# A change to a kernel

A Trainium2 kernel in Tile for eight cores. Each change is traced through the code before it is run; then its result is given, and at the end why.

## The inputs

From the reference program:

~~~python
kernel_name = 'mk_macaron_d1_jaxref_r8_3406a5'
~~~

The reference program's inputs, by name, type and shape, before any split over the cores:

~~~text
L0_attn_x: bfloat16 [4, 512, 128]
L0_attn_Wq: bfloat16 [128, 1024]
L0_attn_Wk: bfloat16 [128, 1024]
L0_attn_Wv: bfloat16 [128, 1024]
L0_attn_Wo: bfloat16 [1024, 128]
L0_ffn_router_w: bfloat16 [128, 8]
L0_ffn_w1: bfloat16 [8, 128, 128]
L0_ffn_w2: bfloat16 [8, 128, 128]
L0_ffn_shared_gate_up: bfloat16 [128, 256]
L0_ffn_shared_down: bfloat16 [128, 128]
L0_ffn_shared_gate_w: bfloat16 [128, 1]
~~~

## The kernel

This version passes the check below.

~~~python
from contextlib import contextmanager
import concourse.bass as bass
import concourse.tile as tile
from concourse import mybir
from concourse.masks import make_identity
F32 = mybir.dt.float32
BF = mybir.dt.bfloat16
H = mybir.dt.float16
ALU = mybir.AluOpType
ACT = mybir.ActivationFunctionType
AX = mybir.AxisListType
BIG = 1.0e30
ORDER = """
pA.6.@m pA.0.@ST eA.6.#0 pQ.0.@ST eA.0.#1 pQ.2.@o eQ.0.#0 pV.0.1.@m eQ.2.#1 pA.2.@ST eV.0.1.#0 S.0.1.@S S.1.0.@S eA.2.#0 pB.0.@ST red.0.1
pQ.4.@m eB.0.#0 pV.3.0.@o eQ.4.#0 pV.2.0.@ST red.1.0 S.0.2.@S eV.3.0.#0 S.0.0.@S red.0.2 eV.2.0.#0 pB.1.@o pA.4.@ST red.0.0 eB.1.#0 pB.4.@m
eA.4.#0 S.1.3.@S S.1.1.@S eB.4.#0 red.1.3 pV.0.0.@ST pV.2.1.@ST red.1.1 eV.0.0.#0 S.5.3.@S eV.2.1.#0 pB.2.@o red.5.3 S.0.3.@S eB.2.#0
qk.0.0.@ST red.0.3 S.1.2.@S pQ.6.@o red.1.2 pV.1.1.@m eQ.6.#0 S.2.1.@S mmax.0 mmax.1 S.3.2.@S eV.1.1.#0 maxes.0 red.2.1 gneg.0.#1 pV.1.0.@o
dd.0 pV.3.1.@m red.3.2 S.2.3.@S alpha.0 eV.1.0.#0 qk.0.1.@ST maxes.1 red.2.3 S.2.2.@S gneg.1.#1 eV.3.1.#0 dd.1 gtr.0.@o red.2.2 S.3.3.@S
gev.0.#0 alpha.1 gtr.1.@m red.3.3 S.2.0.@S gev.1.#0 bias.0.0 red.2.0 S.5.2.@S pexp.0.0 bias.0.1 red.5.2 S.3.0.@S pB.6.@o pexp.0.1 red.3.0
S.3.1.@S qk.1.1.@ST maxes.2 red.3.1 S.5.0.@S eB.6.#0 gneg.2.#1 qk.1.0.@ST dd.2 bias.1.1 red.5.0 S.4.0.@S pexp.1.1 bias.1.0 maxes.3 red.4.0
S.4.3.@S gneg.3.#1 dd.3 rsum.0.0.@o.h1 red.4.3 pexp.1.0 S.7.2.@S gtr.3.@m red.7.2 rsum.0.1 gtr.2.@ST S.5.1.@S gev.2.#0 lscan.0 qk.2.0.@ST
lnl.0 red.5.1 S.4.1.@S bias.2.0 qk.2.1.@ST esub.0.#0 red.4.1 pexp.2.0 S.4.2.@S bias.2.1 red.4.2 S.6.0.@S gev.3.#0 qk.3.0.@ST wscan.0
pexp.2.1 maxes.4 S.6.3.@S red.6.0 gneg.4.#1 bias.3.0 dd.4 gtr.4.@m red.6.3 wexp.0 rsum.2.0.@o.h2 alpha.2 rsum.2.1 pexp.3.0 wbc.0.#0 gev.4.#1
S.6.1.@S S.7.0.@S lscan.2 maxes.5 qk.4.0.@ST red.6.1 gneg.5.#1 alpha.4 bias.4.0 lnl.2 dd.5 wtr.0.@o red.7.0 pexp.4.0 esub.2.#1 gtr.5.@m
qk.4.1.@ST wmul.0.0.#1 bias.4.1 gev.5.#0 S.6.2.@S S.7.3.@S pexp.4.1 qk.3.1.@ST bias.3.1 red.6.2 rsum.1.0.@m.h0 rsum.1.1 pexp.3.1 wscan.2
qk.5.0.@ST red.7.3 S.7.1.@S bias.5.0 wexp.2 wmul.0.1.#1 lscan.1 alpha.3 red.7.1 rsum.3.0.@o.h2 lnl.1 wbc.2.#0 pexp.5.0 rsum.3.1
rsum.4.0.@ST.h0 maxes.6 esub.1.#1 maxes.7 rsum.4.1 lscan.3 gneg.6.#1 wtr.2.@m gneg.7.#0 wscan.1 dd.6 lscan.4 gtr.7.@o wexp.1 gtr.6.@ST
wmul.2.0.#0 lnl.3 qk.5.1.@ST wbc.1.#0 gev.6.#0 bias.5.1 alpha.6 gev.7.#1 lnl.4 qk.6.1.@ST wmul.2.1.#0 pexp.5.1 bias.6.1 wtr.1.@o esub.4.#0
esub.3.#0 wscan.4 pv.2.@m wscan.3 alpha.5 wmul.1.0.#0 wexp.4 wexp.3 pexp.6.1 wbc.4.#0 qk.7.0.@ST oev.2.#1 bias.7.0 wbc.3.#0 wmul.1.1.#0
wtr.4.@m pexp.7.0 dd.7 qk.6.0.@ST wmul.4.0.#1 bias.6.0 wtr.3.@o pexp.6.0 qk.7.1.@ST bias.7.1 wmul.4.1.#1 wmul.3.0.#0 alpha.7 rsum.5.0.@m.h1
pexp.7.1 rsum.5.1 rsum.6.0.@ST.h0 lscan.5 rsum.6.1 wmul.3.1.#0 rsum.7.0.@m.h1 lnl.5 rsum.7.1 esub.5.#0 lscan.6 pv.1.@ST wscan.5 lscan.7
lnl.6 wexp.5 lnl.7 esub.6.#0 pv.4.@m wbc.5.#1 esub.7.#1 wscan.6 wscan.7 wexp.6 wtr.5.@o oev.4.#1 oev.1.#0 wbc.6.#0 pv.3.@ST wexp.7
wmul.5.0.#1 wbc.7.#0 wtr.6.@m oev.3.#0 pv.0.@ST wmul.5.1.#1 wmul.6.0.#1 pv.5.@ST oev.0.#0 wtr.7.@o oev.5.#0 wo.0.0.@S wo.4.0 wo.0.1.@S
wmul.6.1.#1 wmul.7.0 wo.4.1 wo.5.1 wo.3.0 wo.2.1 wo.5.0 wo.1.0 wo.2.0 pv.6.@m wmul.7.1 pv7.0.@ST oev.6.#0 pv7.1.@ST oev7.0.#1 wo.6.0 wo.7.0
oev7.1.#0 wo.6.1 wo.3.1 wo.1.1 wo.7.1
"""
def input_shard_spec():
    return {"L0_attn_x": (("core_a", "core_b"), None, None)}
def kernel(tc, ins, outs):
    nc = tc.nc
    out = outs[0]
    x_d = ins["L0_attn_x"]
    with (
        tc.tile_pool(name="const", bufs=1) as cp,
        tc.tile_pool(name="work", bufs=2) as wp,
        tc.tile_pool(name="psum", bufs=1, space=bass.MemoryType.PSUM) as pp,
    ):
        pid = nc.partition_id()
        half = pid & 1
        partner = (pid & 6) + (1 - half)
        x_sb = cp.tile([128, 4, 128], BF, name="x_sb")
        nc.sync.dma_start(out=x_sb[:], in_=x_d[0].rearrange("(p t) d -> p t d", p=128))
        rw = cp.tile([128, 9], BF, name="rw")
        nc.scalar.dma_start(out=rw[:, 0:8], in_=ins["L0_ffn_router_w"][:, :])
        nc.scalar.dma_start(out=rw[:, 8:9], in_=ins["L0_ffn_shared_gate_w"][:, :])
        w1 = cp.tile([128, 8, 128], BF, name="w1")
        nc.sync.dma_start(out=w1[:], in_=ins["L0_ffn_w1"].rearrange("e d f -> d e f"))
        sgu = cp.tile([128, 256], BF, name="sgu")
        nc.sync.dma_start(out=sgu[:], in_=ins["L0_ffn_shared_gate_up"][:, :])
        w2 = cp.tile([128, 8, 128], BF, name="w2")
        nc.sync.dma_start(out=w2[:], in_=ins["L0_ffn_w2"].rearrange("e f d -> f e d"))
        sd = cp.tile([128, 128], BF, name="sd")
        nc.sync.dma_start(out=sd[:], in_=ins["L0_ffn_shared_down"][:, :])
        wq = cp.tile([128, 1024], BF, name="wq")
        nc.sync.dma_start(out=wq[:], in_=ins["L0_attn_Wq"][:, :])
        wk = cp.tile([128, 1024], BF, name="wk")
        nc.sync.dma_start(out=wk[:], in_=ins["L0_attn_Wk"][:, :])
        wv = cp.tile([128, 1024], BF, name="wv")
        nc.sync.dma_start(out=wv[:], in_=ins["L0_attn_Wv"][:, :])
        wo = cp.tile([128, 8, 128], BF, name="wo")
        nc.sync.dma_start(out=wo[:], in_=ins["L0_attn_Wo"].rearrange("(p r) n -> r p n", r=128))
        nc.scalar.preload_act_table_set("natural_log_exp_and_others")
        ident = cp.tile([128, 128], H, name="ident")
        make_identity(nc, ident[:])
        indP = cp.tile([128, 8, 16], H, name="indP")
        nc.gpsimd.memset(indP[:], 0.0)
        for r0 in (0, 64):
            nc.gpsimd.tensor_copy(indP[r0:r0 + 8], ident[r0:r0 + 8, r0:r0 + 8].unsqueeze(2).to_broadcast([8, 8, 16]))
        NG = 32
        rst = cp.tile([128, NG], F32, name="rst")
        nc.vector.memset(rst[:], 0.0)
        nc.vector.memset(rst[:].rearrange("p (a j) -> p a j", j=8)[:, :, 0:1], -BIG)
        gna = cp.tile([128, 8, 2, 2, 64], H, name="gna")
        nc.gpsimd.memset(gna[:].bitcast(F32), 0.0)
        dda = cp.tile([128, 8, 2, 4, 8], F32, name="dda")
        nc.gpsimd.memset(dda[:, :, 0], -BIG)
        nc.gpsimd.memset(dda[:, :, 1], 0.0)
        gns = [gna[:, k] for k in range(8)]
        dds = [dda[:, k] for k in range(8)]
        msk = cp.tile([128, NG], F32, name="msk")
        nc.gpsimd.memset(msk[:], 1.0)
        nc.gpsimd.memset(msk[:].rearrange("p (a j) -> p a j", j=8)[:, :, 7:8], 0.0)
        last = {}
        region = [0, False]
        placed = {}
        def after(a, b):
            if region[1] and placed.get(id(b)) == region[0]:
                return
            tc.add_manual_dep(a.ins, b.ins.name, mybir.DependencyInfo(mybir.DependencyClass.NoSync, mybir.DependencyReason.DATA), reason="order")
        def place(i):
            placed[id(i)] = region[0] if region[1] else -1
            return i
        @contextmanager
        def in_order():
            region[0] += 1
            with tc.manual_schedule():
                region[1] = True
                yield
                region[1] = False
        def load_set(name):
            i = place(nc.scalar.preload_act_table_set(name))
            if "act" in last:
                after(i, last["act"])
            last["set"] = i
        def act(*a, **k):
            i = place(nc.scalar.activation(*a, **k))
            if "set" in last:
                after(i, last["set"])
            last["act"] = i
            return i
        def layernorm(xin, nm, produce=None):
            st = [wp.tile([128, 6], F32, name=f"st_{nm}", bufs=6) for _ in range(2)]
            one = nm != "c"
            mvb, lvb, rsb = ([wp.tile([128, 2, n], F32, name=f"{v}_{nm}", bufs=6) for _ in range(2)] for v, n in (("mv", 2), ("lv", 1), ("rs", 1)))
            mv, lv, rs = ([v[0 if one else t][:, t] for t in range(2)] for v in (mvb, lvb, rsb))
            xn = [wp.tile([128, 128], H, name=f"xn_{nm}", bufs=6) for _ in range(2)]
            xc = [wp.tile([128, 128], F32, name=f"xc_{nm}", bufs=6) for _ in range(2)]
            if produce is not None:
                for t in range(2):
                    produce(t)
            for t in range(2):
                nc.vector.bn_stats(out=st[t][:], in_=xin[t])
                if not one:
                    nc.vector.bn_aggr(out=mv[t], in_=st[t][:])
                    act(lv[t], mv[t][:, 1:2], ACT.Ln, bias=eps[:, 0:1])
                    act(rs[t], lv[t], ACT.Exp, scale=-0.5)
            if one:
                for t in range(2):
                    nc.vector.bn_aggr(out=mv[t], in_=st[t][:])
                act(lvb[0][:], mvb[0][:, :, 1:2], ACT.Ln, bias=eps[:, 0:1])
                act(rsb[0][:], lvb[0][:], ACT.Exp, scale=-0.5)
            if nm != "b":
                load_set("silu_and_others")
            for t in range(2):
                nc.vector.tensor_scalar(out=xc[t][:], in0=xin[t], scalar1=mv[t][:, 0:1], scalar2=None, op0=ALU.subtract)
            for t in range(2):
                nc.vector.tensor_scalar(out=xn[t][:], in0=xc[t][:], scalar1=rs[t], scalar2=None, op0=ALU.mult)
            if nm == "c":
                for t in range(2):
                    nc.gpsimd.tensor_scalar(out=x2[:, t], in0=xc[t][:], scalar1=mv[t][:, 0:1], scalar2=None, op0=ALU.add)
            xnT = wp.tile([128, 256], H, name=f"xnT_{nm}")
            ps = [pp.tile([128, 128], H, name=f"tp_{nm}", tag=tag) for tag in "mo"]
            for t in range(2):
                tr = nc.tensor.transpose(ps[t][:], xn[t][:], ident[:])
            if nm == "a":
                warmers(1, 256, "S", tr)
            for t in range(2):
                nc.vector.tensor_copy(xnT[:, t * 128:(t + 1) * 128], ps[t][:])
            return xnT
        def ffn(xnT, xin, xout, nm):
            mm = nc.tensor.matmul
            lgp = pp.tile([128, 2, 9], F32, name=f"lg_{nm}", tag="m")
            for t in range(2):
                mm(lgp[:, t, :], lhsT=xnT[:, t * 128:(t + 1) * 128], rhs=rw[:], start=True, stop=True)
            hs = [pp.tile([128, 256], F32, name=f"hs_{nm}", tag="S", bufs=2) for _ in range(2)]
            for k in range(2):
                mm(hs[k][:], lhsT=sgu[:, k * 128:(k + 1) * 128], rhs=xnT[:], start=True, stop=True)
            hh = {0: pp.tile([128, 2, 256], F32, name=f"h0_{nm}", tag="o")[:]}
            hh[4] = pp.tile([128, 2, 256], F32, name=f"h4_{nm}", tag="ST", bufs=2)[:]
            h26 = pp.tile([128, 4, 256], F32, name=f"h2_{nm}", tag="ST", bufs=2)
            hh[2], hh[6] = h26[:, 0:2], h26[:, 2:4]
            def up(e):
                for k in range(2):
                    mm(hh[e][:, k, :], lhsT=w1[:, e + k, :], rhs=xnT[:], start=True, stop=True)
            for e in (0, 2, 6, 4):
                up(e)
            ss = {e: wp.tile([128, 2, 256], H, name=f"ss_{nm}{e}") for e in (0, 2, 4)}
            ss[6], ss[7] = (wp.tile([128, 1, 256], H, name=f"ss_{nm}{e}") for e in (6, 7))
            sg = wp.tile([128, 256], H, name=f"sg_{nm}")
            act(sg[:], hs[0][:], ACT.Silu)
            m8 = wp.tile([128, 2, 8], F32, name=f"m8_{nm}")
            for t in range(2):
                nc.vector.max(out=m8[:, t, :], in_=lgp[:, t, 0:8])
            ex = wp.tile([128, 2, 9], F32, name=f"ex_{nm}")
            nc.vector.tensor_copy(ex[:, :, 8:9], lgp[:, :, 8:9])
            nc.vector.tensor_tensor(out=ex[:, :, 0:8], in0=m8[:], in1=m8[:, :, 0:1].to_broadcast([128, 2, 8]), op=ALU.subtract)
            th = wp.tile([128, 2, 9], F32, name=f"th_{nm}")
            act(th[:], ex[:], ACT.Tanh, scale=0.5)
            tk = wp.tile([128, 2, 2, 8], F32, name=f"tk_{nm}")
            nc.vector.tensor_tensor(out=tk[:], in0=lgp[:, :, 0:8].unsqueeze(2).to_broadcast([128, 2, 2, 8]), in1=m8[:, :, 0:2].unsqueeze(3).to_broadcast([128, 2, 2, 8]), op=ALU.is_ge)
            sg2 = wp.tile([128, 2, 8], F32, name=f"sg2_{nm}")
            nc.vector.scalar_tensor_tensor(out=sg2[:], in0=tk[:, :, 0], scalar=-2.0, in1=tk[:, :, 1], op0=ALU.mult, op1=ALU.add)
            cw = [wp.tile([128, 8], H, name=f"cw_{nm}{t}") for t in range(2)]
            for t in range(2):
                nc.vector.scalar_tensor_tensor(out=cw[t][:], in0=sg2[:, t, :], scalar=th[:, t, 1:2], in1=tk[:, t, 1], op0=ALU.mult, op1=ALU.add)
            pl = nc.gpsimd
            dn = wp.tile([128, 2, 8], F32, name=f"dn_{nm}")
            pl.tensor_scalar(out=dn[:], in0=th[:, :, 0:8], scalar1=-1.0, scalar2=1.0, op0=ALU.mult, op1=ALU.add)
            up1 = wp.tile([128, 2, 8], F32, name=f"up1_{nm}")
            pl.tensor_scalar(out=up1[:], in0=th[:, :, 0:8], scalar1=2.0, scalar2=2.0, op0=ALU.mult, op1=ALU.add)
            rd = wp.tile([128, 2, 8], F32, name=f"rd_{nm}")
            act(ss[0][:], hh[0], ACT.Silu)
            act(ss[2][:], hh[2], ACT.Silu)
            act(ss[4][:], hh[4], ACT.Silu)
            for e in (6, 7):
                act(ss[e][:], hh[6][:, e - 6:e - 5], ACT.Silu)
            su = wp.tile([128, 1, 256], H, name=f"su_{nm}")
            hcs = {8: su}
            nc.vector.tensor_tensor(out=su[:, 0], in0=sg[:], in1=hs[1][:], op=ALU.mult)
            nc.vector.reciprocal(rd[:], dn[:])
            sw = wp.tile([128, 2, 1], F32, name=f"sw_{nm}")
            pl.tensor_scalar(out=sw[:], in0=th[:, :, 8:9], scalar1=0.25, scalar2=0.25, op0=ALU.mult, op1=ALU.add)
            pl.tensor_tensor(out=up1[:], in0=up1[:], in1=rd[:], op=ALU.mult)
            for w in (4, 2, 1):
                pl.tensor_tensor(out=up1[:, :, 0:w], in0=up1[:, :, 0:w], in1=up1[:, :, w:2 * w], op=ALU.add)
            den = wp.tile([128, 2, 1], F32, name=f"den_{nm}")
            pl.tensor_tensor(out=den[:], in0=up1[:, :, 0:1], in1=dn[:, :, 1:2], op=ALU.mult)
            def bcast(e, n, cb):
                for t in range(2):
                    for k in range(n):
                        nc.tensor.transpose(cb[:, k, t * 128:(t + 1) * 128], cw[t][:, e + k:e + k + 1].to_broadcast([128, 128]), ident[:])
            def weigh(e, n, cb):
                hcs[e] = wp.tile([128, n, 256], H, name=f"hc_{nm}{e}")
                nc.vector.tensor_tensor(out=hcs[e][:], in0=ss[e][:], in1=cb, op=ALU.mult)
            def down(e, n, acc):
                for k in range(n):
                    for t in range(2):
                        w = w2[:, e + k, :] if e < 8 else sd[:]
                        last["down"] = mm(acc[:, t, :], lhsT=hcs[e][:, k, t * 128:(t + 1) * 128], rhs=w, start=(e + k in (0, 8) and t == 0), stop=(e + k in (7, 8)), skip_group_check=True)
            def cbt(tag, bufs):
                return pp.tile([128, 2, 256], H, name=f"cb_{nm}", tag=tag, bufs=bufs)
            tmp = [wp.tile([128, 128], F32, name=f"tmp_{nm}{t}") for t in range(2)]
            cb0 = cbt("m", 1)
            bcast(0, 2, cb0)
            cb1 = cbt("S", 2)
            bcast(2, 2, cb1)
            weigh(0, 2, cb0[:])
            cb2 = cbt("S", 2)
            bcast(4, 2, cb2)
            weigh(2, 2, cb1[:])
            cb3 = cbt("o", 1)
            bcast(6, 2, cb3)
            ys = pp.tile([128, 2, 128], F32, name=f"ys_{nm}", tag="ST", bufs=2)
            for t in range(2):
                mm(ys[:, t], lhsT=su[:, 0, t * 128:(t + 1) * 128], rhs=sd[:], start=(t == 0), stop=(t == 1), skip_group_check=True)
            nc.scalar.activation(tmp[1][:], ys[:, 1], ACT.Copy, scale=sw[:, 1, :])
            if nm == "a":
                load_set("natural_log_exp_and_others")
            pl.tensor_tensor(out=tmp[1][:], in0=tmp[1][:], in1=xin[:, 1, :], op=ALU.add)
            y = pp.tile([128, 2, 128], F32, name=f"y_{nm}", tag="m")
            down(0, 2, y)
            weigh(4, 2, cb2[:])
            down(2, 2, y)
            weigh(6, 1, cb3[:, 0:1])
            weigh(7, 1, cb3[:, 1:2])
            down(4, 2, y)
            rec = wp.tile([128, 2], F32, name=f"rec_{nm}")
            nc.vector.reciprocal(rec[:], den[:, :, 0])
            down(6, 1, y)
            down(7, 1, y)
            nc.vector.scalar_tensor_tensor(out=tmp[0][:], in0=ys[:, 0], scalar=sw[:, 0, :], in1=xin[:, 0, :], op0=ALU.mult, op1=ALU.add)
            def finish(t):
                nc.vector.scalar_tensor_tensor(out=xout[:, t, :], in0=y[:, t, :], scalar=rec[:, t:t + 1], in1=tmp[t][:], op0=ALU.mult, op1=ALU.add)
            return finish
        eps = cp.tile([128, 1], F32, name="eps")
        nc.vector.memset(eps[:], 1e-5)
        idx = cp.tile([128, 4], H, name="idx")
        warm = cp.tile([128, 512], H, name="warm")
        nc.vector.memset(warm[:].bitcast(F32), 0.0)
        nc.vector.tensor_copy(idx[:, 0:1], warm[:, bass.ds(half, 1)])
        def warmers(n, w, tag, dep):
            for _ in range(n):
                wps = pp.tile([128, 512], F32, name="wps", tag=tag, bufs=2)
                w_i = nc.tensor.matmul(wps[:, 0:w], lhsT=warm[:, 0:128], rhs=warm[:, 0:w], start=True, stop=True)
                if dep is not None:
                    after(w_i, dep)
        wps = pp.tile([128, 512], F32, name="wps", tag="S", bufs=2)
        nc.tensor.matmul(wps[:, 0:256], lhsT=warm[:, 0:128], rhs=warm[:, bass.ds(half * 256, 256)], start=True, stop=True)
        warmers(4, 512, "S", None)
        warmers(1, 256, "S", None)
        xo = x_sb[:, bass.ds(half * 2, 2), :]
        xnT = layernorm([xo[:, t, :] for t in range(2)], "a")
        x1 = cp.tile([128, 2, 128], F32, name="x1")
        with in_order():
            finish1 = ffn(xnT, xo, x1, "a")
            warmers(12, 256, "S", None)
            x2T = layernorm([x1[:, t, :] for t in range(2)], "b", finish1)
        ind8 = cp.tile([128, 8], H, name="ind8")
        ind8f = cp.tile([128, 8], F32, name="ind8f")
        nc.vector.tensor_reduce(out=ind8f[:], in_=ident[:].rearrange("p (j i) -> p j i", i=16), axis=AX.X, op=ALU.add)
        nc.vector.tensor_copy(ind8[:], ind8f[:])
        x1p = cp.tile([128, 2, 2, 128], BF, name="x1p")
        nc.gpsimd.tensor_copy(x1p[:, 0], x1[:])
        nc.gpsimd.tensor_tensor(out=x1p[:, 1], in0=x1[:], in1=x1p[:, 0], op=ALU.subtract)
        xall = cp.tile([128, 8, 256], H, name="xall")
        with tc.collective(replica_groups=[list(range(8))], shared_outs=[xall[:]], sems=1) as cc:
            (recv,) = cc.sems
            inc = cc.remote_dma_broadcast_einops(xall[:], x2T[:], remote_sem=recv, repeat="R p f -> S p R f")
            cc.wait_inc(recv, inc, acquire=[xall[:]])
        QT = cp.tile([128, 8, 256], H, name="QT")
        KT = cp.tile([128, 8, 512], H, name="KT")
        V = cp.tile([128, 4, 16, 64], H, name="V")
        oT = cp.tile([128, 8, 256], H, name="oT")
        vec, sca, pool = nc.vector, nc.scalar, nc.gpsimd
        SPLIT = 2
        ts = {}
        BUFS = {"S": 2, "ST": 2, "m": 1, "o": 1}
        GROUP = {0: 1, 1: 1, 2: 2, 4: 2, 6: 2}
        def ptile(key, shape, dt, tag):
            if tag == "ST":
                big = pp.tile([128, 1024 if dt == F32 else 2048], dt, name="st", tag="ST", bufs=2)
                n = 1
                for d in shape[1:]:
                    n *= d
                t = big[:, 0:n]
                ts["big", key] = big
                if len(shape) == 3:
                    t = t.rearrange("p (a b) -> p a b", a=shape[1])
                elif len(shape) == 4:
                    t = t.rearrange("p (a b c) -> p a b c", a=shape[1], b=shape[2])
            else:
                t = pp.tile(shape, dt, name=f"ps_{tag}", tag=tag, bufs=BUFS[tag])[:]
            ts[key] = t
            return t
        def wtile(key, shape, dt, bufs=8):
            ts[key] = wp.tile(shape, dt, name=f"w_{key[0]}", bufs=bufs)
            return ts[key]
        def evac(out, in_, alt, scale=None):
            if alt:
                if scale is None:
                    vec.tensor_copy(out, in_)
                else:
                    vec.tensor_scalar(out=out, in0=in_, scalar1=scale, scalar2=None, op0=ALU.mult)
            elif scale is None:
                sca.copy(out, in_)
            else:
                sca.activation(out, in_, ACT.Copy, scale=scale)
        theirs = xall[:].rearrange("p r f -> p (r f)")
        def proj2(out, w, p, n, rhs):
            for i in range(n):
                nc.tensor.matmul(out[:, i, :], lhsT=w[:, (p + i) * 128:(p + i + 1) * 128], rhs=rhs, start=True, stop=True)
        def o_pA(p, _, tag, alt, heat):
            proj2(ptile(("A", p), [128, 2, 256], F32, tag), wk, p, 2, x2T[:])
        def o_eA(p, _, tag, alt, heat):
            evac(KT[:, p:p + 2, 0:256], ts["A", p], alt)
        def o_pB(p, _, tag, alt, heat):
            proj2(ptile(("B", p), [128, GROUP[p], 256], F32, tag), wk, p, GROUP[p], theirs[:, bass.ds(partner * 256, 256)])
        def o_eB(p, _, tag, alt, heat):
            evac(KT[:, p:p + GROUP[p], 256:512], ts["B", p], alt)
        def o_pQ(p, _, tag, alt, heat):
            proj2(ptile(("Q", p), [128, 2, 256], F32, tag), wq, p, 2, x2T[:])
        def o_eQ(p, _, tag, alt, heat):
            evac(QT[:, p:p + 2, :], ts["Q", p], alt, 0.125)
        def o_pV(kt, a, tag, alt, heat):
            v = ptile(("V", kt, a), [128, 512], F32, tag)
            lhsT = x2T[:, kt * 128:(kt + 1) * 128] if kt < 2 else theirs[:, bass.ds(partner * 256 + (kt - 2) * 128, 128)]
            nc.tensor.matmul(v, lhsT=lhsT, rhs=wv[:, a * 512:(a + 1) * 512], start=True, stop=True)
        def o_eV(kt, a, tag, alt, heat):
            evac(V[:, kt, 8 * a:8 * a + 8, :].rearrange("p h d -> p (h d)"), ts["V", kt, a], alt)
        def o_S(p, k, tag, alt, heat):
            qt, par = divmod(k, 2)
            rows = slice(par * 64, par * 64 + 64)
            s = ptile(("S", p, k), [128, 512], F32, tag)
            if p < SPLIT:
                for q in range(2):
                    nc.tensor.matmul(s[:, q * 256:(q + 1) * 256], lhsT=QT[rows, p, q * 128:(q + 1) * 128], rhs=KT[rows, p, qt * 256:(qt + 1) * 256], start=True, stop=True)
            else:
                nc.tensor.matmul(s, lhsT=QT[rows, p, qt * 128:(qt + 1) * 128], rhs=KT[rows, p, :], start=True, stop=True)
        def o_red(p, k, tag, alt, heat):
            for n in ("bm", "bo"):
                if (n, p) not in ts and (n == "bm" or p < SPLIT):
                    wtile((n, p), [128, 4, 8], F32)
            if p < SPLIT:
                o = ts["bm" if k < 2 else "bo", p][:].rearrange("p (q r) j -> p q r j", r=2)[:, :, k % 2, :]
                vec.tensor_reduce(out=o, in_=ts["S", p, k].rearrange("p (q t j i) -> p q j t i", q=2, j=8, i=16), axis=AX.XY, op=ALU.max)
            else:
                vec.tensor_reduce(out=ts["bm", p][:, k, :], in_=ts["S", p, k].rearrange("p (t j i) -> p j t i", j=8, i=16), axis=AX.XY, op=ALU.max)
        def o_mmax(p, _, tag, alt, heat):
            vec.tensor_tensor(out=ts["bm", p][:], in0=ts["bm", p][:], in1=ts["bo", p][:], op=ALU.max)
        def o_maxes(p, _, tag, alt, heat):
            m = wtile(("mx", p), [128, NG], F32)
            vec.tensor_tensor_scan(out=m[:], data0=rst[:], data1=ts["bm", p][:].rearrange("p a j -> p (a j)"), initial=-BIG, op0=ALU.add, op1=ALU.max)
        def gview(p):
            return gns[p].rearrange("p a b s -> p (a b) s")[:, :, 0:8], ts["mx", p][:].rearrange("p (a j) -> p a j", j=8)
        def o_gneg(p, _, tag, alt, heat):
            g, m3 = gview(p)
            (pool if alt else vec).tensor_scalar(out=g, in0=m3, scalar1=-1.0, scalar2=None, op0=ALU.mult)
        def o_dd(p, _, tag, alt, heat):
            g, m3 = gview(p)
            dd = dds[p]
            pool.tensor_tensor(out=dd[:, 0, :, 1:8], in0=g[:, :, 1:8], in1=g[:, :, 0:7], op=ALU.subtract)
            pool.tensor_tensor(out=dd[:, 1, :, 0:7], in0=m3[:, :, 0:7], in1=g[:, :, 1:8], op=ALU.add)
        def o_gtr(p, _, tag, alt, heat):
            gp = ptile(("gp", p), [128, 2, 128], H, tag)
            for qt in range(2):
                nc.tensor.transpose(gp[:, qt, :], gns[p][:, qt].rearrange("p b s -> p (b s)"), ident[:])
        def o_gev(p, _, tag, alt, heat):
            gT = wtile(("gT", p), [128, 256], H)
            evac(gT[:], ts["gp", p].rearrange("p a b -> p (a b)"), alt)
        def o_alpha(p, _, tag, alt, heat):
            al = wtile(("al", p), [128, NG], F32)
            act(al[:], dds[p][:, 0].rearrange("p a j -> p (a j)"), ACT.Exp)
        def o_qk(p, kk, tag, alt, heat):
            if ("PT", p) not in ts:
                wtile(("PT", p), [128, 2, 4, 256], H, bufs=8)
            st = ptile(("st", p, kk), [128, 2, 2, 256], F32, tag)
            for k1 in range(2):
                kt = 2 * kk + k1
                for par in range(2):
                    rows = slice(par * 64, par * 64 + 64)
                    nc.tensor.matmul(st[:, par, k1, :], lhsT=KT[rows, p, kt * 128:(kt + 1) * 128], rhs=QT[rows, p, :], start=(k1 == 0), stop=False, skip_group_check=True)
        def o_bias(p, kk, tag, alt, heat):
            for k1 in range(2):
                for par in range(2):
                    rows = slice(par * 64, par * 64 + 64)
                    nc.tensor.matmul(ts["st", p, kk][:, par, k1, :], lhsT=indP[rows].rearrange("p j i -> p (j i)"), rhs=ts["gT", p][rows, :], start=False, stop=True, skip_group_check=True)
        def o_pexp(p, kk, tag, alt, heat):
            act(ts["PT", p][:, :, 2 * kk:2 * kk + 2, :], ts["st", p, kk], ACT.Exp)
        def o_rsum(p, kk, tag, alt, heat):
            if kk == 0:
                ptile(("rp", p), [128, NG], F32, tag)
                if tag == "ST":
                    for _ in range(heat):
                        nc.tensor.matmul(ts["big", ("rp", p)][:, 512:1024], lhsT=warm[:, 0:128], rhs=warm[:], start=True, stop=True)
            for c in range(4):
                qt, par = divmod(c, 2)
                for kt in (2 * kk, 2 * kk + 1):
                    nc.tensor.matmul(ts["rp", p][:, c * 8:c * 8 + 8], lhsT=ts["PT", p][:, par, kt, qt * 128:(qt + 1) * 128], rhs=ind8[:], start=(kt == 0 and c == 0), stop=(kt == 3), skip_group_check=True)
        def o_lscan(p, _, tag, alt, heat):
            l = wtile(("l", p), [128, NG], F32)
            vec.tensor_tensor_scan(out=l[:], data0=ts["al", p][:], data1=ts["rp", p], initial=0.0, op0=ALU.mult, op1=ALU.add)
        def o_lnl(p, _, tag, alt, heat):
            ln = wtile(("ln", p), [128, NG], F32)
            act(ln[:], ts["l", p][:], ACT.Ln)
        def o_esub(p, _, tag, alt, heat):
            e = wtile(("e", p), [128, NG], F32)
            (pool if alt else vec).tensor_tensor(out=e[:], in0=dds[p][:, 1].rearrange("p a j -> p (a j)"), in1=ts["ln", p][:], op=ALU.subtract)
        def o_wscan(p, _, tag, alt, heat):
            lw = wtile(("lw", p), [128, NG], F32)
            vec.tensor_tensor_scan(out=lw[:, ::-1], data0=msk[:, ::-1], data1=ts["e", p][:, ::-1], initial=0.0, op0=ALU.mult, op1=ALU.add)
        def o_wexp(p, _, tag, alt, heat):
            w = wtile(("w", p), [128, NG], H)
            act(w[:], ts["lw", p][:], ACT.Exp)
        def o_wbc(p, _, tag, alt, heat):
            w16 = wtile(("w16", p), [128, 4, 128], H)
            (vec if alt else pool).tensor_copy(w16[:].rearrange("p a (j i) -> p (a j) i", i=16), ts["w", p][:].unsqueeze(2).to_broadcast([128, NG, 16]))
        def o_wtr(p, _, tag, alt, heat):
            W = ptile(("W", p), [128, 2, 256], H, tag)
            for c in range(4):
                qt, par = divmod(c, 2)
                nc.tensor.transpose(W[:, par, qt * 128:(qt + 1) * 128], ts["w16", p][:, c, :], ident[:])
        def o_wcp(p, _, tag, alt, heat):
            w = wtile(("Ws", p), [128, 2, 256], H)
            sca.copy(w[:].rearrange("p a b -> p (a b)"), ts["W", p].rearrange("p a b -> p (a b)"))
        def o_wmul(p, i, tag, alt, heat):
            PT, W = ts["PT", p], ts["W", p]
            if ("Ws", p) in ts:
                par, kk = divmod(i, 2)
                v = PT[:, par, 2 * kk:2 * kk + 2]
                pool.tensor_tensor(out=v, in0=v, in1=ts["Ws", p][:, par, :].unsqueeze(1).to_broadcast([128, 2, 256]), op=ALU.mult)
            elif alt:
                if i == 0:
                    vec.tensor_tensor(out=PT[:], in0=PT[:], in1=W.unsqueeze(2).to_broadcast([128, 2, 4, 256]), op=ALU.mult)
            elif p < 7:
                vec.tensor_tensor(out=PT[:, i], in0=PT[:, i], in1=W[:, i, :].unsqueeze(1).to_broadcast([128, 4, 256]), op=ALU.mult)
            else:
                q = slice(i * 128, i * 128 + 128)
                vec.tensor_tensor(out=PT[:, :, :, q], in0=PT[:, :, :, q], in1=W[:, :, q].unsqueeze(2).to_broadcast([128, 2, 4, 128]), op=ALU.mult)
        def pv_mm(o, p, q):
            for kt in range(4):
                for par in range(2):
                    nc.tensor.matmul(o[par * 64:par * 64 + 64, :], lhsT=V[:, kt, 2 * p + par, :], rhs=ts["PT", p][:, par, kt, q], start=(kt == 0), stop=(kt == 3))
        def o_pv(p, _, tag, alt, heat):
            pv_mm(ptile(("op", p), [128, 256], F32, tag), p, slice(0, 256))
        def o_oev(p, _, tag, alt, heat):
            evac(oT[:, p, :], ts["op", p], alt)
        def o_pv7(q, _, tag, alt, heat):
            pv_mm(ptile(("op7", q), [128, 128], F32, tag), 7, slice(q * 128, q * 128 + 128))
        def o_oev7(q, _, tag, alt, heat):
            evac(oT[:, 7, q * 128:(q + 1) * 128], ts["op7", q], alt)
        def o_wo(p, qt, tag, alt, heat):
            first = ("ap", qt) not in ts
            if first:
                ptile(("ap", qt), [128, 128], F32, tag or "S")
                ts["wo", qt] = 0
                for k in range(2):
                    nc.tensor.matmul(ts["ap", qt], lhsT=ident[:], rhs=x1p[:, k, qt, :], start=(k == 0), stop=False, skip_group_check=True)
            ts["wo", qt] += 1
            last["wo"] = nc.tensor.matmul(ts["ap", qt], lhsT=oT[:, p, qt * 128:(qt + 1) * 128], rhs=wo[:, p, :], start=False, stop=(ts["wo", qt] == 8), skip_group_check=True)
        table = {k[2:]: f for k, f in list(locals().items()) if k.startswith("o_")}
        order = in_order()
        order.__enter__()
        for word in ORDER.split():
            f = word.split(".")
            ids = [int(v) for v in f[1:] if v.isdigit()] + [0]
            opt = {v[0]: v[1:] for v in f[1:] if not v.isdigit()}
            table[f[0]](ids[0], ids[1], opt.get("@"), int(opt.get("#", 0)), int(opt.get("h", 0)))
        order.__exit__(None, None, None)
        x2 = cp.tile([128, 2, 128], F32, name="x2")
        with in_order():
            warmers(9, 256, "ST", None)
            x3T = layernorm([ts["ap", t] for t in range(2)], "c")
        mine = cp.tile([128, 2, 128], BF, name="mine")
        with in_order():
            finish3 = ffn(x3T, x2[:], mine, "c")
            for t in range(2):
                finish3(t)
        every = cp.tile([128, 8, 256], BF, name="every")
        flat = mine[:].rearrange("p t d -> p (t d)")
        full = out.rearrange("b (p h t) d -> p b h (t d)", p=128, h=2)
        with tc.collective(replica_groups=[list(range(8))], shared_outs=[every[:]], sems=4) as cc:
            parts = [slice(32 * k, 32 * k + 32) for k in range(4)]
            incs = [cc.remote_dma_broadcast_einops(every[q], flat[q], remote_sem=sem, repeat="R p f -> S p R f") for q, sem in zip(parts, cc.sems)]
            for q, sem, inc in zip(parts, cc.sems, incs):
                cc.wait_inc(sem, inc, acquire=[every[q]])
        for q, eng in zip(parts, (nc.sync, nc.scalar) * 2):
            eng.dma_start(out=full[q], in_=every[q].rearrange("p (b h) f -> p b h f", h=2))
~~~

## The check

Each version is built for the chip and then run in the instruction-level simulator with its race detector on. The run must end, and the outputs must be finite and agree with the reference within bounds. A version can fail by a data race, a semaphore race, a deadlock, NaN or inf, wrong values, a read of memory that it has not written, or a refusal by the build. The simulator fills memory that was never written with NaN and refuses most reads of bytes that still belong to an earlier tile. Tile gives a tile its slot at its first write; tiles of one tag take their slots in the order in which the code first writes them, while other ready work may be reordered; a deadlock over slots is found when the kernel is built.

## Change 1, to the kernel above

~~~diff
--- before.py
+++ after.py
@@ -153,41 +153,42 @@
             for t in range(2):
                 tr = nc.tensor.transpose(ps[t][:], xn[t][:], ident[:])
             if nm == "a":
-                warmers(1, 256, "S", tr)
+                warmers(1, 256, "S", None)
             for t in range(2):
                 nc.vector.tensor_copy(xnT[:, t * 128:(t + 1) * 128], ps[t][:])
             return xnT
         def ffn(xnT, xin, xout, nm):
             mm = nc.tensor.matmul
-            lgp = pp.tile([128, 2, 9], F32, name=f"lg_{nm}", tag="m")
-            for t in range(2):
-                mm(lgp[:, t, :], lhsT=xnT[:, t * 128:(t + 1) * 128], rhs=rw[:], start=True, stop=True)
+            lgp = [pp.tile([128, 9], F32, name=f"lg_{nm}", tag=tag, bufs=bufs) for tag, bufs in (("m", 1), ("ST", 2))]
+            for t in range(2):
+                mm(lgp[t][:], lhsT=xnT[:, t * 128:(t + 1) * 128], rhs=rw[:], start=True, stop=True)
             hs = [pp.tile([128, 256], F32, name=f"hs_{nm}", tag="S", bufs=2) for _ in range(2)]
             for k in range(2):
                 mm(hs[k][:], lhsT=sgu[:, k * 128:(k + 1) * 128], rhs=xnT[:], start=True, stop=True)
             hh = {0: pp.tile([128, 2, 256], F32, name=f"h0_{nm}", tag="o")[:]}
-            hh[4] = pp.tile([128, 2, 256], F32, name=f"h4_{nm}", tag="ST", bufs=2)[:]
-            h26 = pp.tile([128, 4, 256], F32, name=f"h2_{nm}", tag="ST", bufs=2)
-            hh[2], hh[6] = h26[:, 0:2], h26[:, 2:4]
+            h24 = pp.tile([128, 4, 256], F32, name=f"h2_{nm}", tag="ST", bufs=2)
+            hh[2], hh[4] = h24[:, 0:2], h24[:, 2:4]
+            hh[6] = pp.tile([128, 2, 256], F32, name=f"h6_{nm}", tag="ST", bufs=2)[:]
             def up(e):
                 for k in range(2):
                     mm(hh[e][:, k, :], lhsT=w1[:, e + k, :], rhs=xnT[:], start=True, stop=True)
-            for e in (0, 2, 6, 4):
+            for e in (0, 2, 4, 6):
                 up(e)
             ss = {e: wp.tile([128, 2, 256], H, name=f"ss_{nm}{e}") for e in (0, 2, 4)}
             ss[6], ss[7] = (wp.tile([128, 1, 256], H, name=f"ss_{nm}{e}") for e in (6, 7))
             sg = wp.tile([128, 256], H, name=f"sg_{nm}")
             act(sg[:], hs[0][:], ACT.Silu)
             m8 = wp.tile([128, 2, 8], F32, name=f"m8_{nm}")
-            for t in range(2):
-                nc.vector.max(out=m8[:, t, :], in_=lgp[:, t, 0:8])
             ex = wp.tile([128, 2, 9], F32, name=f"ex_{nm}")
-            nc.vector.tensor_copy(ex[:, :, 8:9], lgp[:, :, 8:9])
+            for t in range(2):
+                nc.vector.max(out=m8[:, t, :], in_=lgp[t][:, 0:8])
+                nc.vector.tensor_copy(ex[:, t, 8:9], lgp[t][:, 8:9])
             nc.vector.tensor_tensor(out=ex[:, :, 0:8], in0=m8[:], in1=m8[:, :, 0:1].to_broadcast([128, 2, 8]), op=ALU.subtract)
             th = wp.tile([128, 2, 9], F32, name=f"th_{nm}")
             act(th[:], ex[:], ACT.Tanh, scale=0.5)
             tk = wp.tile([128, 2, 2, 8], F32, name=f"tk_{nm}")
-            nc.vector.tensor_tensor(out=tk[:], in0=lgp[:, :, 0:8].unsqueeze(2).to_broadcast([128, 2, 2, 8]), in1=m8[:, :, 0:2].unsqueeze(3).to_broadcast([128, 2, 2, 8]), op=ALU.is_ge)
+            for t in range(2):
+                nc.vector.tensor_tensor(out=tk[:, t], in0=lgp[t][:, 0:8].unsqueeze(1).to_broadcast([128, 2, 8]), in1=m8[:, t, 0:2].unsqueeze(2).to_broadcast([128, 2, 8]), op=ALU.is_ge)
             sg2 = wp.tile([128, 2, 8], F32, name=f"sg2_{nm}")
             nc.vector.scalar_tensor_tensor(out=sg2[:], in0=tk[:, :, 0], scalar=-2.0, in1=tk[:, :, 1], op0=ALU.mult, op1=ALU.add)
             cw = [wp.tile([128, 8], H, name=f"cw_{nm}{t}") for t in range(2)]
@@ -207,7 +208,14 @@
             su = wp.tile([128, 1, 256], H, name=f"su_{nm}")
             hcs = {8: su}
             nc.vector.tensor_tensor(out=su[:, 0], in0=sg[:], in1=hs[1][:], op=ALU.mult)
-            nc.vector.reciprocal(rd[:], dn[:])
+            sw = wp.tile([128, 2, 1], F32, name=f"sw_{nm}")
+            pl.tensor_scalar(out=sw[:], in0=th[:, :, 8:9], scalar1=0.25, scalar2=0.25, op0=ALU.mult, op1=ALU.add)
+            act(ss[4][:], hh[4], ACT.Silu)
+            for e in (6, 7):
+                act(ss[e][:], hh[6][:, e - 6:e - 5], ACT.Silu)
+            su = wp.tile([128, 1, 256], H, name=f"su_{nm}")
+            hcs = {8: su}
+            nc.vector.tensor_tensor(out=su[:, 0], in0=sg[:], in1=hs[1][:], op=ALU.mult)
             sw = wp.tile([128, 2, 1], F32, name=f"sw_{nm}")
             pl.tensor_scalar(out=sw[:], in0=th[:, :, 8:9], scalar1=0.25, scalar2=0.25, op0=ALU.mult, op1=ALU.add)
             pl.tensor_tensor(out=up1[:], in0=up1[:], in1=rd[:], op=ALU.mult)
@@ -222,11 +230,10 @@
             def weigh(e, n, cb):
                 hcs[e] = wp.tile([128, n, 256], H, name=f"hc_{nm}{e}")
                 nc.vector.tensor_tensor(out=hcs[e][:], in0=ss[e][:], in1=cb, op=ALU.mult)
-            def down(e, n, acc):
-                for k in range(n):
-                    for t in range(2):
-                        w = w2[:, e + k, :] if e < 8 else sd[:]
-                        last["down"] = mm(acc[:, t, :], lhsT=hcs[e][:, k, t * 128:(t + 1) * 128], rhs=w, start=(e + k in (0, 8) and t == 0), stop=(e + k in (7, 8)), skip_group_check=True)
+            def down(e, n):
+                for t in range(2):
+                    for k in range(e, e + n):
+                        last["down"] = mm(y[t][:], lhsT=hcs[e][:, k - e, t * 128:(t + 1) * 128], rhs=w2[:, k, :], start=(k == 0), stop=(k == 7))
             def cbt(tag, bufs):
                 return pp.tile([128, 2, 256], H, name=f"cb_{nm}", tag=tag, bufs=bufs)
             tmp = [wp.tile([128, 128], F32, name=f"tmp_{nm}{t}") for t in range(2)]
@@ -235,6 +242,7 @@
             cb1 = cbt("S", 2)
             bcast(2, 2, cb1)
             weigh(0, 2, cb0[:])
+            nc.vector.reciprocal(rd[:], dn[:])
             cb2 = cbt("S", 2)
             bcast(4, 2, cb2)
             weigh(2, 2, cb1[:])
@@ -247,20 +255,20 @@
             if nm == "a":
                 load_set("natural_log_exp_and_others")
             pl.tensor_tensor(out=tmp[1][:], in0=tmp[1][:], in1=xin[:, 1, :], op=ALU.add)
-            y = pp.tile([128, 2, 128], F32, name=f"y_{nm}", tag="m")
-            down(0, 2, y)
+            y = [pp.tile([128, 128], F32, name=f"y_{nm}", tag=tag, bufs=bufs) for tag, bufs in (("m", 1), ("S", 2))]
+            down(0, 2)
             weigh(4, 2, cb2[:])
-            down(2, 2, y)
+            down(2, 2)
             weigh(6, 1, cb3[:, 0:1])
             weigh(7, 1, cb3[:, 1:2])
-            down(4, 2, y)
+            down(4, 2)
+            down(6, 1)
+            down(7, 1)
+            nc.vector.scalar_tensor_tensor(out=tmp[0][:], in0=ys[:, 0], scalar=sw[:, 0, :], in1=xin[:, 0, :], op0=ALU.mult, op1=ALU.add)
             rec = wp.tile([128, 2], F32, name=f"rec_{nm}")
             nc.vector.reciprocal(rec[:], den[:, :, 0])
-            down(6, 1, y)
-            down(7, 1, y)
-            nc.vector.scalar_tensor_tensor(out=tmp[0][:], in0=ys[:, 0], scalar=sw[:, 0, :], in1=xin[:, 0, :], op0=ALU.mult, op1=ALU.add)
             def finish(t):
-                nc.vector.scalar_tensor_tensor(out=xout[:, t, :], in0=y[:, t, :], scalar=rec[:, t:t + 1], in1=tmp[t][:], op0=ALU.mult, op1=ALU.add)
+                nc.vector.scalar_tensor_tensor(out=xout[:, t, :], in0=y[t][:], scalar=rec[:, t:t + 1], in1=tmp[t][:], op0=ALU.mult, op1=ALU.add)
             return finish
         eps = cp.tile([128, 1], F32, name="eps")
         nc.vector.memset(eps[:], 1e-5)
@@ -279,9 +287,9 @@
         warmers(4, 512, "S", None)
         warmers(1, 256, "S", None)
         xo = x_sb[:, bass.ds(half * 2, 2), :]
-        xnT = layernorm([xo[:, t, :] for t in range(2)], "a")
         x1 = cp.tile([128, 2, 128], F32, name="x1")
         with in_order():
+            xnT = layernorm([xo[:, t, :] for t in range(2)], "a")
             finish1 = ffn(xnT, xo, x1, "a")
             warmers(12, 256, "S", None)
             x2T = layernorm([x1[:, t, :] for t in range(2)], "b", finish1)
~~~

### Trace

1. The diff, hunk by hunk.
 - `warmers(1, 256, "S", tr)` becomes `None`: one PE dependency dropped, tag "S".
 - `lgp` becomes two [128, 9] F32 PSUM tiles, tags "m" and "ST".
 - `h24` holds `hh[2]` and `hh[4]`; `hh[6]` gets its own "ST" tile; `up` order becomes 0, 2, 4, 6.
 - `max`, the copy to `ex` and the `is_ge` into `tk` go per t.
 - After the first `su` multiply, `reciprocal(rd, dn)` is removed and a block is added: `sw`, `ss[4]`, `ss[6]`, `ss[7]`, `su`, `hcs`, each a second time.
 - `down` drops `acc`, loops t outside, and writes `y[t][:]`.
 - `nc.vector.reciprocal(rd[:], dn[:])` is put after `weigh(0, 2, cb0[:])`.
 - `y` becomes two tiles, tags "m" and "S"; `rec` moves below the downs; `finish` reads `y[t]`.
 - `layernorm(..., "a")` moves into `in_order()`.

2. Warmer. In layernorm "a", the transposes precede `warmers(1, 256, "S", None)` in code, and the call now sits in `in_order()`. There `after` would have returned early for instructions placed in the region only. The dropped edge carried no data: `wps` is never read and reads only `warm`, which was set by `nc.vector.memset(warm[:].bitcast(F32), 0.0)`. Closed.

3. Logits. `mm(lgp[t][:], lhsT=xnT[:, t*128:...], rhs=rw[:], start=True, stop=True)` writes columns 0 to 8 for t=0 in the "m" slot and t=1 in an "ST" slot. "m" was last used by `tp` (ps[0]), which is read by `tensor_copy(xnT[:, 0:128], ps[0])` before. `max` reads 0:8 and the copy reads 8:9; both are written. `tk[:, t]` is [128, 2, 8]; `lgp[t][:, 0:8].unsqueeze(1)` broadcast gives [128, 2, 8] and `m8[:, t, 0:2].unsqueeze(2)` broadcast gives the same. One operand is PSUM, the other SBUF, which meets the Trainium skill's limit of one PSUM tensor input for VectorE. Shapes close.

4. Slots of "ST", two of them. First writes in code order in ffn: `lgp[1]`, `h24` (at up(2)), `h6` (at up(6)), `ys`. Does up(6) wait for something behind itself? It needs the slot of `lgp[1]`, whose last reader is the `tk` op for t=1 on VectorE. The vector queue before it holds max, copy, max, copy, subtract, tk t=0; these need `lgp` and `m8` only, and their matmuls precede up(0). No wait on up(6). `ys` needs h24 or h6 free: h24 is read by `act(ss[2])`, `act(ss[4])` twice; these need up(2) and up(4). They sit before `ys` in code and need nothing from it. No cycle. A [128, 4, 256] F32 tile takes 4096 bytes, two banks, as before.

5. Banks within the tiles. `hh[2]` is h24[:, 0:2], 2 KiB, one bank; `hh[4]` the next. Each `up` writes two 1 KiB columns with `start=True`. The second start clears bits for the first half of that bank, not data; nothing accumulates onto it afterwards. The Trainium skill says `first_mm` clears bits only. Closed.

6. The "S" slots: hs[0], hs[1], cb1, cb2, then `y[1]`. y[1]'s first write is in `down(0, 2)`; it needs cb1 or cb2 free. cb1 is read by `weigh(2, 2, cb1[:])`, earlier in code and needing `cw` and `ss[2]` only. hs[0] and hs[1] are read by `act(sg)` and the two `su` multiplies, all before. After y[1], `warmers(12, 256, "S", None)` come before `finish1`; the warmers need at worst cb2's slot (freed by `weigh(4)`) or y[1]'s slot after `finish1(1)`, a vector op that depends on no warmer. No cycle.

7. `down`. For e=0, n=2: t=0, k=0 (start), k=1; then t=1, k=0 (start), k=1. Middle, e=4: k=4, 5, neither flag. Last, e=7: `range(7, 8)`, `hcs[7][:, 0, ...]`, stop. Each y[t] has its own tile, so neither start clears the other's bits. `weigh(6, 1)` and `weigh(7, 1)` supply `hcs[6]`, `hcs[7]`. `hcs` is rebound by the second `hcs = {8: su}` before any `weigh`, so no entry is lost. The shared expert uses `su` directly in the `ys` matmuls. Closed.

8. The duplicated block. `act(ss[4])`, `act(ss[6])`, `act(ss[7])` repeat the same values into the same tiles from h24 and h6, still live. The second `su` and `sw` are further tiles of their tags, bufs 2, both fully written before use. The Silu set is the one loaded. Redundant, but no harm.

9. The moved reciprocal. Who writes `rd` before its first read? `rd = wp.tile([128, 2, 8], F32, name=f"rd_{nm}")` only names it. The sole writer is `nc.vector.reciprocal(rd[:], dn[:])`. Formerly it stood just before `sw`, ahead of `pl.tensor_tensor(out=up1[:], in0=up1[:], in1=rd[:], op=ALU.mult)`. The new position is after `weigh(0, 2, cb0[:])`, and that comes after the `up1` multiply, after the three folding adds and after the `den` multiply. The added block contains no reciprocal: it goes from the `su` multiply to `sw` directly.

10. Could a dependency still order the reciprocal first? Tile takes dependencies from the access history in the traced order; the read of `rd` comes with no earlier write, so no RAW edge exists, and the later reciprocal becomes a write after a read. The region is `in_order()`, so the code order on each engine is kept besides. Nor is there an older `rd_a` with data: ffn "a" is the first user, and "c" uses the tag `rd_c`. So 16 F32 per partition are read unwritten. At this point `rd` has not even been given a slot, since a slot comes with the first write.

11. Consequence in values. Were the bytes served, they would be the NaN fill, entering `up1`, then `den`, `rec`, and `x1`. The read itself is met earlier.

12. The remaining places. `rec` reads `den[:, :, 0]`, written on GpSimd before it; `finish` gets [128, 128] F32 per t; tmp[0] reads `ys[:, 0]` still held. The moved layernorm "a" uses `eps`, `idx` and `warm` set above it; `load_set("silu_and_others")` follows the Ln and Exp acts in code. Nothing there fails.

13. Weighing. Slots and banks close without a cycle or race. One fault is certain on every schedule: the `up1` multiply on GpSimd reads `rd` before its only writer, in both ffn calls, first in "a". The forecast is a refused read of memory never written; NaN reaching `den` would be the same fault seen later, and a refusal at build for a tile without a slot is a lesser possibility.

Verdict before the run: it reads memory that it has not written, or goes out of bounds (chance of passing: 2 in 100).

### Result

The version read memory that it had not written, or went out of bounds.

~~~text
concourse.bass_interp.WorkerFailure: Worker process crashed during simulation: 1 (exit code 1), 2 (exit code 1), 3 (exit code 1), 4 (exit code 1), 5 (exit code 1), 6 (exit code 1), 7 (exit code 1), 8 (exit code 1)
Worker 1 raised RuntimeError: Attempt to read data for sbuf tensor rd_a_253 (id: 51) accessed memory that's uninitialized
(The other workers' errors are in this exception's `raised`, and on stderr.)
~~~

## Trying a fix

Step 9 found this fault. The SBUF tensor `rd_a_253` (id: 51), reported by Worker 1, is `rd` in ffn "a". The other seven workers' own messages are not printed. The single `reciprocal` must again precede the `up1` multiply; that one place serves both ffn calls.

~~~diff
--- before.py
+++ after.py
@@ -219,4 +219,5 @@
             sw = wp.tile([128, 2, 1], F32, name=f"sw_{nm}")
             pl.tensor_scalar(out=sw[:], in0=th[:, :, 8:9], scalar1=0.25, scalar2=0.25, op0=ALU.mult, op1=ALU.add)
+            nc.vector.reciprocal(rd[:], dn[:])
             pl.tensor_tensor(out=up1[:], in0=up1[:], in1=rd[:], op=ALU.mult)
             for w in (4, 2, 1):
@@ -243,5 +244,4 @@
             bcast(2, 2, cb1)
             weigh(0, 2, cb0[:])
-            nc.vector.reciprocal(rd[:], dn[:])
             cb2 = cbt("S", 2)
             bcast(4, 2, cb2)
~~~

All 16 values of `rd` per partition are now written before GpSimd reads them. The vector queue waits for `dn`, whose chain needs only earlier `ex` and `th`, so no cycle arises. The build already accepted the PSUM slots, and no tile is added. The repeated block rewrites equal values. A fault in the later phases, hidden until now by the early stop, remains the main risk. Chance of passing: 88 in 100.

The patched version passed the check.

The run confirms that the reciprocal's place was the fault and that it hid no second one that this check finds; the patched version was not run on a chip. The patch cures it: `rd` is written before the multiply. It gives up the reciprocal's later place, after `weigh(0, 2, cb0[:])`. Moving the multiply, the folding adds and the `den` product below that reciprocal would keep it. The repeated Silu, `su` and `sw` lines stay, redundant.

## Why change 1 failed

The deciding rule is that a tile's first write must be traced before its first read, because a dependency can only tie a read to a write traced before it. It comes from the code and the message. Before the change, the reciprocal stood ahead of the GpSimd multiply, so that dependency existed. A chip would be harmed (not run): the multiply would take leftover bytes, and these reach `den`, `rec` and `x1`.

The trace in hindsight. The forecast was right, and by the real cause. Steps 9 and 10 decided it, and both findings hold: the sole writer comes too late, and no dependency restores the order. One detail is false: step 12 says that the moved layernorm uses `idx`, but its code never reads `idx`. It uses `eps`, and `warm` through `warmers`, so the forecast does not change.

The result settles the doubt left in step 13: the build did not refuse the read, and the simulator stopped at it, in the call for "a". The patched version keeps the new PSUM layout, so the slot findings of steps 4 and 6 held in its build and simulator run. It also keeps the duplicated block of step 8, which did no harm there, as that step said.

To carry over. When a change moves a tile's only writer past other code, list every reader of that tile and check that each still comes after the writer, including readers next to or inside a duplicated block.
